# Latent (remote) attention weighing produced already transposed, with its normalisation split from the local one

A Trainium2 kernel in raw Bass, reviewed for correctness before it was run.

## The reference

~~~python
import numpy as np
import jax
import jax.numpy as jnp
def _softmax(x, axis=-1):
    return jax.nn.softmax(x, axis=axis)
def _gelu(x):
    return jax.nn.gelu(x, approximate=True)
def _silu(x):
    return jax.nn.silu(x)
def _sigmoid(x):
    return jax.nn.sigmoid(x)
def _layernorm(x, axis=-1, eps=1e-05):
    m = jnp.mean(x, axis=axis, keepdims=True)
    v = jnp.var(x, axis=axis, keepdims=True)
    return (x - m) / jnp.sqrt(v + eps)
def _scatter_add(tgt, idx, src, axis=0):
    return tgt.at[idx].add(src)
def _segment_sum(src, seg, n):
    return jax.ops.segment_sum(src, seg, n)
kernel_name = 'mk_seq_postln_d1_jaxref_r8_0e5d3e'
def setup_inputs(seed: int=0):
    np.random.seed(seed)
    _w = jnp.asarray
    def _L0_attn_setup():
        import jax, jax.numpy as jnp
        import numpy as np
        D_MODEL = 128
        N_HEADS = 16
        LATENT_HEADS = 8
        LATENT_DIM = 64
        N_LATENTS = 64
        WINDOW = 32
        HEAD_DIM = D_MODEL // N_HEADS
        LAT_HD = LATENT_DIM // LATENT_HEADS
        B, S = (2, 512)
        def _pool_to_latents(x):
            Bx, Sx, C = x.shape
            chunk = max(1, Sx // N_LATENTS)
            return x.reshape(Bx, N_LATENTS, chunk, C).mean(axis=2)
        def _local_window_attn(Q, K, V):
            Bx, H, Sx, D = Q.shape
            W = WINDOW
            nb = Sx // W
            Qb = Q.reshape(Bx, H, nb, W, D)
            Kp = jnp.pad(K, ((0, 0), (0, 0), (W, 0), (0, 0))).reshape(Bx, H, nb + 1, W, D)
            Vp = jnp.pad(V, ((0, 0), (0, 0), (W, 0), (0, 0))).reshape(Bx, H, nb + 1, W, D)
            Kw = jnp.concatenate([Kp[:, :, :-1], Kp[:, :, 1:]], axis=3)
            Vw = jnp.concatenate([Vp[:, :, :-1], Vp[:, :, 1:]], axis=3)
            i = jnp.arange(W)[:, None]
            j = jnp.arange(2 * W)[None, :]
            base = (j > i) & (j <= i + W)
            blk0 = (jnp.arange(nb) > 0)[:, None, None] | (j >= W)[None, :, :]
            mask = base[None, :, :] & blk0
            sc = jnp.einsum('bhnid,bhnjd->bhnij', Qb, Kw) / np.sqrt(D).astype(np.float32)
            sc = jnp.where(mask[None, None], sc, -jnp.inf)
            p = jax.nn.softmax(sc, axis=-1)
            out = jnp.einsum('bhnij,bhnjd->bhnid', p, Vw)
            return out.reshape(Bx, H, Sx, D)
        key = jax.random.key(seed)
        ks = jax.random.split(key, 11)
        std = 0.02
        w = lambda k, shp: jax.random.normal(k, shp, jnp.float32) * std
        return {'x': jax.random.normal(ks[0], (B, S, D_MODEL), jnp.float32), 'wq': w(ks[1], (D_MODEL, D_MODEL)), 'wk': w(ks[2], (D_MODEL, D_MODEL)), 'wv': w(ks[3], (D_MODEL, D_MODEL)), 'wgq': w(ks[4], (D_MODEL, LATENT_DIM)), 'wgk': w(ks[5], (D_MODEL, LATENT_DIM)), 'wgv': w(ks[6], (D_MODEL, LATENT_DIM)), 'r_out_w': w(ks[7], (LATENT_DIM, D_MODEL)), 'gate_local_w': w(ks[8], (N_HEADS, HEAD_DIM)), 'gate_remote_w': w(ks[9], (N_HEADS, HEAD_DIM)), 'w_out': w(ks[10], (D_MODEL, D_MODEL))}
    _L0_attn_in = _L0_attn_setup()
    def _L0_ffn_setup():
        import jax, jax.numpy as jnp
        import numpy as np
        HIDDEN = 128
        NUM_EXPERTS = 8
        TOP_K = 2
        B, S = (2, 256)
        key = jax.random.key(seed)
        k1, k2, k3, k4, k5 = jax.random.split(key, 5)
        d, dff, E = (HIDDEN, 4 * HIDDEN, NUM_EXPERTS)
        x = jax.random.normal(k1, (B, S, d), dtype=jnp.float32)
        W1 = jax.random.normal(k2, (E, d, dff), dtype=jnp.float32) * (1.0 / np.sqrt(d))
        b1 = jax.random.normal(k3, (E, dff), dtype=jnp.float32) * 0.01
        W2 = jax.random.normal(k4, (E, dff, d), dtype=jnp.float32) * (1.0 / np.sqrt(dff))
        b2 = jax.random.normal(k5, (E, d), dtype=jnp.float32) * 0.01
        return {'x': x, 'W1': W1, 'b1': b1, 'W2': W2, 'b2': b2}
    _L0_ffn_in = _L0_ffn_setup()
    _d = {'L0_attn_x': _L0_attn_in['x'], 'L0_attn_wq': _L0_attn_in['wq'], 'L0_attn_wk': _L0_attn_in['wk'], 'L0_attn_wv': _L0_attn_in['wv'], 'L0_attn_wgq': _L0_attn_in['wgq'], 'L0_attn_wgk': _L0_attn_in['wgk'], 'L0_attn_wgv': _L0_attn_in['wgv'], 'L0_attn_r_out_w': _L0_attn_in['r_out_w'], 'L0_attn_gate_local_w': _L0_attn_in['gate_local_w'], 'L0_attn_gate_remote_w': _L0_attn_in['gate_remote_w'], 'L0_attn_w_out': _L0_attn_in['w_out'], 'L0_ffn_W1': _L0_ffn_in['W1'], 'L0_ffn_b1': _L0_ffn_in['b1'], 'L0_ffn_W2': _L0_ffn_in['W2'], 'L0_ffn_b2': _L0_ffn_in['b2']}
    _x0 = _d['L0_attn_x']
    _d['L0_attn_x'] = jax.random.normal(jax.random.fold_in(jax.random.key(seed), 1), (4, 512, 128), dtype=_x0.dtype)
    del _x0
    return _d
def reference(L0_attn_x, L0_attn_wq, L0_attn_wk, L0_attn_wv, L0_attn_wgq, L0_attn_wgk, L0_attn_wgv, L0_attn_r_out_w, L0_attn_gate_local_w, L0_attn_gate_remote_w, L0_attn_w_out, L0_ffn_W1, L0_ffn_b1, L0_ffn_W2, L0_ffn_b2):
    def _L0_attn_ref(x, wq, wk, wv, wgq, wgk, wgv, r_out_w, gate_local_w, gate_remote_w, w_out):
        import jax, jax.numpy as jnp
        import numpy as np
        D_MODEL = 128
        N_HEADS = 16
        LATENT_HEADS = 8
        LATENT_DIM = 64
        N_LATENTS = 64
        WINDOW = 32
        HEAD_DIM = D_MODEL // N_HEADS
        LAT_HD = LATENT_DIM // LATENT_HEADS
        B, S = (2, 512)
        def _pool_to_latents(x):
            Bx, Sx, C = x.shape
            chunk = max(1, Sx // N_LATENTS)
            return x.reshape(Bx, N_LATENTS, chunk, C).mean(axis=2)
        def _local_window_attn(Q, K, V):
            Bx, H, Sx, D = Q.shape
            W = WINDOW
            nb = Sx // W
            Qb = Q.reshape(Bx, H, nb, W, D)
            Kp = jnp.pad(K, ((0, 0), (0, 0), (W, 0), (0, 0))).reshape(Bx, H, nb + 1, W, D)
            Vp = jnp.pad(V, ((0, 0), (0, 0), (W, 0), (0, 0))).reshape(Bx, H, nb + 1, W, D)
            Kw = jnp.concatenate([Kp[:, :, :-1], Kp[:, :, 1:]], axis=3)
            Vw = jnp.concatenate([Vp[:, :, :-1], Vp[:, :, 1:]], axis=3)
            i = jnp.arange(W)[:, None]
            j = jnp.arange(2 * W)[None, :]
            base = (j > i) & (j <= i + W)
            blk0 = (jnp.arange(nb) > 0)[:, None, None] | (j >= W)[None, :, :]
            mask = base[None, :, :] & blk0
            sc = jnp.einsum('bhnid,bhnjd->bhnij', Qb, Kw) / np.sqrt(D).astype(np.float32)
            sc = jnp.where(mask[None, None], sc, -jnp.inf)
            p = jax.nn.softmax(sc, axis=-1)
            out = jnp.einsum('bhnij,bhnjd->bhnid', p, Vw)
            return out.reshape(Bx, H, Sx, D)
        Bx, Sx, _ = x.shape
        chunk = max(1, Sx // N_LATENTS)
        Q = (x @ wq).reshape(Bx, Sx, N_HEADS, HEAD_DIM).transpose(0, 2, 1, 3)
        K = (x @ wk).reshape(Bx, Sx, N_HEADS, HEAD_DIM).transpose(0, 2, 1, 3)
        V = (x @ wv).reshape(Bx, Sx, N_HEADS, HEAD_DIM).transpose(0, 2, 1, 3)
        local = _local_window_attn(Q, K, V)
        GQ = (x @ wgq).reshape(Bx, Sx, LATENT_HEADS, LAT_HD).transpose(0, 2, 1, 3)
        GK = _pool_to_latents(x @ wgk).reshape(Bx, N_LATENTS, LATENT_HEADS, LAT_HD).transpose(0, 2, 1, 3)
        GV = _pool_to_latents(x @ wgv).reshape(Bx, N_LATENTS, LATENT_HEADS, LAT_HD).transpose(0, 2, 1, 3)
        lsc = jnp.einsum('bhsd,bhnd->bhsn', GQ, GK) / np.sqrt(LAT_HD).astype(np.float32)
        lmask = jnp.arange(N_LATENTS)[None, :] <= (jnp.arange(Sx) // chunk)[:, None]
        lsc = jnp.where(lmask[None, None], lsc, -jnp.inf)
        lp = jax.nn.softmax(lsc, axis=-1)
        rem = jnp.einsum('bhsn,bhnd->bhsd', lp, GV)
        rem = rem.transpose(0, 2, 1, 3).reshape(Bx, Sx, LATENT_DIM) @ r_out_w
        rem = rem.reshape(Bx, Sx, N_HEADS, HEAD_DIM).transpose(0, 2, 1, 3)
        gl = jax.nn.sigmoid(jnp.einsum('bhsd,hd->bhs', Q, gate_local_w))[..., None]
        gr = jax.nn.sigmoid(jnp.einsum('bhsd,hd->bhs', Q, gate_remote_w))[..., None]
        out = gl * local + gr * rem
        out = out.transpose(0, 2, 1, 3).reshape(Bx, Sx, D_MODEL)
        return out @ w_out
    def _L0_ffn_ref(x, W1, b1, W2, b2):
        import jax, jax.numpy as jnp
        import numpy as np
        HIDDEN = 128
        NUM_EXPERTS = 8
        TOP_K = 2
        B, S = (2, 256)
        Bm, Sm, d = x.shape
        E = W1.shape[0]
        x_flat = x.reshape(-1, d)
        h = jnp.mod(x_flat[:, :TOP_K].sum(axis=1).astype(jnp.int32), E)
        sel = jnp.stack([h, jnp.mod(h + 1, E)], axis=1)
        def step(acc, params):
            e, W1e, b1e, W2e, b2e = params
            w = jnp.any(sel == e, axis=1).astype(x.dtype) / TOP_K
            y = jnp.maximum(x_flat @ W1e + b1e, 0.0) @ W2e + b2e
            return (acc + w[:, None] * y, None)
        init = jnp.zeros_like(x_flat)
        out_flat, _ = jax.lax.scan(step, init, (jnp.arange(E), W1, b1, W2, b2))
        return out_flat.reshape(Bm, Sm, d)
    x = L0_attn_x
    x = _layernorm(x + _L0_attn_ref(x, L0_attn_wq, L0_attn_wk, L0_attn_wv, L0_attn_wgq, L0_attn_wgk, L0_attn_wgv, L0_attn_r_out_w, L0_attn_gate_local_w, L0_attn_gate_remote_w, L0_attn_w_out), axis=-1)
    x = _layernorm(x + _L0_ffn_ref(x, L0_ffn_W1, L0_ffn_b1, L0_ffn_W2, L0_ffn_b2), axis=-1)
    return x
_drawn_inputs = setup_inputs
def setup_inputs(seed=0):
    import zlib
    import numpy as np
    out = dict(_drawn_inputs(seed))
    spreads = {}
    factors = {'L0_attn_wq': 8.0,
     'L0_attn_wk': 7.371,
     'L0_attn_wv': 3.114,
     'L0_attn_wgq': 8.0,
     'L0_attn_wgk': 8.0,
     'L0_attn_wgv': 7.367,
     'L0_attn_r_out_w': 7.57,
     'L0_attn_gate_local_w': 8.0,
     'L0_attn_gate_remote_w': 8.0,
     'L0_attn_w_out': 2.752,
     'L0_ffn_b1': 8.0,
     'L0_ffn_b2': 8.0}
    for name, (base, spread) in spreads.items():
        noise = np.random.default_rng([zlib.crc32(name.encode()), seed]).standard_normal(out[name].shape)
        drawn = base * np.exp(spread * noise) if base else spread * noise
        out[name] = jnp.asarray(drawn.astype(out[name].dtype))
    for name, factor in factors.items():
        out[name] = (out[name] * factor).astype(out[name].dtype)
    return out
~~~

## The kernel before

This version passed the check below.

Parts that the change does not touch are left out, as marked.

~~~python
from contextlib import ExitStack
import concourse.bass as bass
from concourse import mybir
ALU = mybir.AluOpType
ACT = mybir.ActivationFunctionType
AX = mybir.AxisListType
F32 = mybir.dt.float32
BF16 = mybir.dt.bfloat16
I32 = mybir.dt.int32
U32 = mybir.dt.uint32
P = 128
NEG = -1.0e30
ROUND = 12582912.0
def bass_windowed_latent_attention_hash_moe(
    nc, x, wq, wk, wv, wgq, wgk, wgv, r_out_w, gate_l, gate_r, w_out, W1, b1, W2, b2, out, seg,
):
    NB, S, D = x.shape
    H, HD = gate_l.shape
    LD = wgq.shape[1]
    LH = LD // HD
    W = 32
    NL = 64
    CH = S // NL
    LB = P // CH
    GO = 2 * P
    VG = W * 2 + 2 * 16
    E, _, F = W1.shape
    FC = F // P
    KT_ = S // P
    T = NB * KT_
    BLK = P // W
    HP = H // 2
    LP = LH // 2
    PW = 2 * HD + 2
    SCALE = float(HD) ** -0.5
    EPS = 1e-5
    SEG = seg.shape[0] // E
    BA = FC // 2
    XW = D + 1
    EARLY = T - KT_
    FULL = (EARLY * P - E * (P - 1) + P - 1) // P
    HEAD = FULL - 1
    WR = 3
    SLOTS = T + E + 1
    with ExitStack() as ctx:
        def sb(name, shape, dt=F32):
            return ctx.enter_context(nc.sbuf_tensor(name, shape, dt))
        def bank(name, dt=F32):
            return ctx.enter_context(nc.psum_tensor(name, [P, 512], dt))
        def sem(name):
            return ctx.enter_context(nc.semaphore(name))
        x_tok = sb("x_tok", [P, T, D])
        wq_s, wk_s, wv_s, wout_s = (sb(n, [P, P]) for n in ("wq_s", "wk_s", "wv_s", "wout_s"))
        wgq_s, wgk_s = (sb(n, [P, P]) for n in ("wgq_s", "wgk_s"))
        wgv_s = sb("wgv_s", [P, LD])
        rout_s = sb("rout_s", [P, P])
        gcol = sb("gcol", [P, 2])
        ident = sb("ident", [P, P])
        warm = sb("warm", [1, 1])
        half = sb("half", [P, 2])
# ... lines 61 to 65 left out
        neg64 = sb("neg64", [P, NL])
        headmask = sb("headmask", [P, LD])
        xT = sb("xT", [P, 2, W + S])
        KT = sb("KT", [P, 2, S])
        QT = sb("QT", [P, 2, S])
        Kx = sb("Kx", [P, 2, 4, W + S])
        xp = sb("xp", [P, 2, NL])
        xph = sb("xph", [P, KT_, LH, LB])
        GQT = sb("GQT", [P, 2, S])
        GKs = sb("GKs", [P, 2, NL])
        GKx = sb("GKx", [P, 2, KT_, LH, LB])
        GVr = sb("GVr", [P, KT_ * LD])
        GVx = sb("GVx", [P, 2, KT_, LP, PW])
        wqT = sb("wqT", [P, P])
        wvg = sb("wvg", [P, 2, D // 2 + 2 * H])
        gex = sb("gex", [P, 2, 2 * H])
        gat = sb("gat", [P, KT_, 2 * H])
        Vx = sb("Vx", [P, 2, BLK, HP, PW])
        Pr = sb("Pr", [P, 2, 3, 512])
        PTs = sb("PTs", [P, 3, 4, P])
        mx = sb("mx", [P, 3, 8], BF16)
        minus = sb("minus", [P, P], BF16)
        rs = sb("rs", [P, 2, HP + LP, 2])
        grs = sb("grs", [P, 2, H])
        loc = sb("loc", [P, 2, D])
        rem = sb("rem", [P, 2, P])
        remT = sb("remT", [P, P])
        att0 = sb("att0", [P, D])
        att = sb("att", [P, D])
        attT = sb("attT", [P, P])
        y = sb("y", [P, 2, D])
        st = sb("st", [P, 2, 6])
        mv = sb("mv", [P, 2, 2])
        rstd = sb("rstd", [P, 2, 1])
        x1 = sb("x1", [P, T, XW])
        before = sb("before", [P, P], BF16)
        ones = sb("ones", [P, P], BF16)
        eint = sb("eint", [P, 3 * E], I32)
# ... lines 104 to 116 left out
        Z = E
# ... lines 118 to 148 left out
        y2 = sb("y2", [P, FULL, D])
        st2 = sb("st2", [P, 6])
        mv2 = sb("mv2", [P, FULL, 2])
        rstd2 = sb("rstd2", [P, FULL])
        yo = sb("yo", [P, FULL, D])
        idx = sb("idx", [P, 1], U32)
        bS = [ctx.enter_context(nc.psum_tensor(f"bS{j}", [P, 1024], F32)) for j in range(2)]
        own = [bS[j][:].rearrange("p (z c) -> p z c", c=256)[:, 0:4:3, :] for j in range(2)]
        bT = bank("bT")
        bV = bank("bV")
        bJ = bank("bJ")
        bL = bank("bL")
        rT, rM, aT, wO = (bL[:, i * P:(i + 1) * P] for i in range(4))
        bA, bB, bX, bY, bC = bS[0][:, 0:512], bS[0][:, 512:1024], bS[1][:, 0:512], bV, bT
        x_in = [sem(f"x_in{b}") for b in range(NB)]
        wk_in, wq_in, wgq_in, wg_in, wv_in, wo_in, g_in = (
            sem(n) for n in ("wk_in", "wq_in", "wgq_in", "wg_in", "wv_in", "wo_in", "g_in"))
        gmat_ok = sem("gmat_ok")
        ident_ok = sem("ident_ok")
        heads_ok = sem("heads_ok")
        masks_ok = sem("masks_ok")
        vconst_ok = sem("vconst_ok")
        pj_ready = sem("pj_ready")
        pj_free = sem("pj_free")
        kx_done = sem("kx_done")
# ... lines 174 to 176 left out
        gates_ok = sem("gates_ok")
        wv_ok = sem("wv_ok")
        scores, maxed, shifted, exped = ([sem(f"{n}_{j}") for j in ("a", "b", "l")]
                                         for n in ("scores", "maxed", "shifted", "exped"))
        minus_ok = sem("minus_ok")
        rows_ok = sem("rows_ok")
        neg64_ok = sem("neg64_ok")
        latent_ok = sem("latent_ok")
        turned = sem("turned")
        turned_out = sem("turned_out")
        pv_done = sem("pv_done")
        normed = sem("normed")
        remT_up = sem("remT_up")
        remT_out = sem("remT_out")
        rem_up = sem("rem_up")
        gated = sem("gated")
        attT_up = sem("attT_up")
        attT_out = sem("attT_out")
        proj_up = sem("proj_up")
        summed = sem("summed")
        stats = sem("stats")
        ln_done = sem("ln_done")
        dve_step = sem("dve_step")
        pool_step = sem("pool_step")
        stored = sem("stored")
        marked = sem("marked")
# ... lines 203 to 274 left out
        def _(sp):
# ... lines 276 to 288 left out
            sp.dma_start(seg.rearrange("(e s) w -> s e w", e=E)[0:P, :, :],
                         padrows[:].unsqueeze(1).to_broadcast([P, E, XW])).then_inc(padded, 16)
            for t in range(T):
                sp.wait_ge(exped[1], t + 1)
# ... lines 293 to 345 left out
        def _(pool):
            count = [0]
            def link(ins):
                count[0] += 1
                ins.then_inc(pool_step, 1)
                pool.wait_ge(pool_step, count[0])
            def keep(v, base, pattern, mult, fill=0.0):
                link(nc.gpsimd.affine_select(out=v, in_=v, compare_op=ALU.is_ge, fill=fill, base=base,
                                             pattern=pattern, channel_multiplier=mult))
# ... lines 355 to 360 left out
            nc.gpsimd.affine_select(out=neg4[0:W, :, :], in_=neg4[0:W, :, :], compare_op=ALU.is_ge, fill=NEG, base=W,
                                    pattern=[[0, 2], [-1, 2 * W]], channel_multiplier=1).then_inc(masks_ok, 1)
            link(nc.gpsimd.memset(neg64[LD:, :], 0.0))
            nc.gpsimd.affine_select(out=neg64[LD:, :], in_=neg64[LD:, :], compare_op=ALU.is_ge, fill=NEG, base=0,
                                    pattern=[[-1, NL]], channel_multiplier=1).then_inc(neg64_ok, 1)
            pool.wait_ge(neg64_ok, 1)
            nc.gpsimd.memset(half[:, 0:1], -0.5)
            nc.gpsimd.memset(half[:, 1:2], EPS)
            link(nc.gpsimd.memset(blk16[:], 1.0))
            keep(blk16[:], 0, [[-HD, H]], 1)
            keep(blk16[:], HD - 1, [[HD, H]], -1)
            link(nc.gpsimd.tensor_tensor(slot4[:], blk16[:, 0:4], blk16[:, 4:8], ALU.add))
            link(nc.gpsimd.tensor_tensor(slot4[:], slot4[:], blk16[:, 8:12], ALU.add))
            nc.gpsimd.tensor_tensor(slot4[:], slot4[:], blk16[:, 12:16], ALU.add).then_inc(heads_ok, 1)
            def latent_constants():
                link(nc.gpsimd.memset(headmask[:], 1.0 / CH))
                keep(headmask[:], 0, [[-LB, LH], [0, HD]], 1)
                keep(headmask[:], LB - 1, [[LB, LH], [0, HD]], -1)
            def negated_identity():
                link(nc.gpsimd.memset(minus[:], 0.0))
                nc.gpsimd.affine_select(out=minus[:], in_=minus[:], compare_op=ALU.not_equal, fill=-1.0, base=0,
                                        pattern=[[-1, P]], channel_multiplier=1).then_inc(minus_ok, 1)
            def latent_counts():
                link(nc.gpsimd.tensor_scalar(
                    GVx[:, :, :, :, 2 * HD:].rearrange("p q m a c -> p (q m) a c"),
                    headmask[:].rearrange("p (a c d) -> p a c d", c=2, d=HD)[:, :, :, 0].unsqueeze(1).to_broadcast(
                        [P, 2 * KT_, LP, 2]), float(CH), None, ALU.mult))
            def routing_constants():
                nc.gpsimd.memset(ones[:], 1.0)
                link(nc.gpsimd.memset(before[:], 1.0))
                keep(before[:], -1, [[1, P]], -1)
                link(nc.gpsimd.memset(padrows[:], 0.0))
                nc.gpsimd.iota(padrows[:, D:XW].bitcast(I32), pattern=[[0, 1]], base=T * P,
                               channel_multiplier=0).then_inc(pad_ok, 1)
                link(nc.gpsimd.iota(eint[:, 0:E], pattern=[[SEG, E]], base=P, channel_multiplier=0))
                link(nc.gpsimd.iota(eint[:, E:2 * E], pattern=[[1, E]], base=-3 * E, channel_multiplier=0))
                link(nc.gpsimd.iota(eint[:, 2 * E:], pattern=[[1, E]], base=0, channel_multiplier=0))
                link(nc.gpsimd.tensor_copy(efl[:], eint[:]))
                link(nc.gpsimd.tensor_copy(nextrow[:], efl[:, 0:E]))
# ... lines 400 to 403 left out
            def gate_columns():
                pool.wait_ge(g_in, 32)
                for q in range(2):
                    nc.gpsimd.tensor_scalar(gmat[:, q * H:(q + 1) * H], blk16[:], gcol[:, q:q + 1], None,
                                            ALU.mult).then_inc(gmat_ok, 1)
            def expand_k(t):
                b, k = divmod(t, KT_)
# ... lines 411 to 414 left out
            def expand_gk(b):
                pool.wait_ge(pj_free, pj[("G", b)] + 1)
                q = b % 2
                for m in (slice(0, 1), slice(1, KT_)):
                    n = m.stop - m.start
                    nc.gpsimd.tensor_tensor(
                        GKx[0:LD, q, m, :, :],
                        GKs[0:LD, q, m.start * LB:m.stop * LB].rearrange("p (m l) -> p m l", l=LB).unsqueeze(2).to_broadcast(
                            [LD, n, LH, LB]),
                        blk16[0:LD, 0:LH].unsqueeze(1).unsqueeze(3).to_broadcast([LD, n, LH, LB]),
                        ALU.mult).then_inc(gk_done, 1)
                nc.gpsimd.tensor_tensor(
                    GVx[:, q, :, :, 0:2 * HD],
                    GVr[:].rearrange("p (m a c) -> p m a c", m=KT_, a=LP),
                    headmask[:].rearrange("p (a c) -> p a c", a=LP).unsqueeze(1).to_broadcast([P, KT_, LP, 2 * HD]),
                    ALU.mult).then_inc(gv_done, 1)
            def layernorm(t):
                q = t % 2
                pool.wait_ge(stats, t + 1)
                link(nc.gpsimd.tensor_scalar(rstd[:, q, :], mv[:, q, 1:2], EPS, None, ALU.add))
                ins = nc.gpsimd.tensor_tensor(rstd[:, q, :], rstd[:, q, :], half[:, 0:1], ALU.pow)
                if t == T - 1:
                    ins.then_inc(rstd_ok, 1)
                    return
                link(ins)
                nc.gpsimd.tensor_scalar(x1[:, t, 0:D], y[:, q, :], mv[:, q, 0:1], rstd[:, q, :],
                                        ALU.subtract, ALU.mult).then_inc(ln_done, 1)
            def scatter(c, rows, done):
                pool.wait_ge(placed, c + 1)
                if c == 0:
                    pool.wait_ge(padded, 16)
                for t in rows:
                    pool.wait_ge(ln_done, t + 1)
                    nc.gpsimd.indirect_dma_start(seg, bass.IndirectOffsetOnAxis(ap=pos[:, t:t + 1], axis=0),
                                                 x1[:, t, :], None).then_inc(done, 16)
            latent_constants()
            gate_columns()
# ... lines 452 to 483 left out
            def deviation(k):
# ... lines 485 to 488 left out
                nc.gpsimd.tensor_tensor(rstd2[:, s:s + 1], rstd2[:, s:s + 1], half[:, 0:1], ALU.pow).then_inc(rs_ok, 1)
            def store(k, at):
                pool.wait_ge(out_in, k * 16)
                nc.gpsimd.tensor_copy(idx[:], at.bitcast(U32)).then_inc(idx_ok, 1)
                pool.wait_ge(table_ok, 1)
                pool.wait_ge(idx_ok, k + 1)
# ... lines 495 to 500 left out
            for j in range(HEAD):
# ... lines 502 to 505 left out
                nc.gpsimd.indirect_dma_start(
                    rows_out, bass.IndirectOffsetOnAxis(ap=xrow[:, j * XW + D:(j + 1) * XW].bitcast(U32), axis=0),
                    yo[:, j, :], None, bounds_check=T * P - 1, oob_is_err=False).then_inc(out_in, 16)
            deviation(HEAD)
            pool.wait_ge(full_in[HEAD], 16)
# ... lines 511 to 521 left out
        def _(act):
            act.dma_start(wk_s[:], wk).then_inc(wk_in, 16)
            act.dma_start(wq_s[:], wq).then_inc(wq_in, 16)
            def take(use):
                kind, n = use
                act.wait_ge(pj_ready, pj[use] + 1)
                q = n % 2
                src = early_bank.get(use, bJ)
# ... lines 530 to 543 left out
                elif kind == "R":
                    if n >= 1:
                        act.wait_ge(placed, n)
                    m = (len(chunks[n]) + 1) * E
                    i = nc.scalar.copy(ranks[:].rearrange("p k e -> p (k e)")[:, 0:m], bJ[:, 0:m])
                elif kind == "V":
                    if n >= 2:
                        act.wait_ge(pv_done, 3 * (n - 1))
                    for c in range(2):
                        h = slice(64 * c, 64 * c + 64)
# ... lines 554 to 558 left out
                    if n >= 2:
                        act.wait_ge(gates_ok, n - 1)
                    i = nc.scalar.activation(gex[:, q, :], bJ[:, GO:GO + 2 * H], ACT.Exp, scale=-1.0)
                else:
                    if n >= 1:
                        act.wait_ge(gk_done, 2 * n)
                        act.wait_ge(gv_done, n)
                    nc.scalar.mul(GKs[:, q, :], src[:, 0:NL], 1.0 / CH)
                    i = nc.scalar.copy(GVr[:], src[:, NL:NL + KT_ * LD])
                i.then_inc(pj_free, 1)
            def exp(t, j):
                k = t % KT_
                act.wait_ge(shifted[j], t + 1)
                if j == 0:
                    act.wait_ge(shifted[2], t + 1)
                if j == 2:
                    act.wait_ge(shifted[0], t + 1)
                if t >= 2:
                    act.wait_ge(turned, 3 * (t - 2) + j + 1)
                if j < 2:
                    nc.scalar.activation(Pr[:, t % 2, j, :].rearrange("p (z c) -> p z c", z=2), own[j], ACT.Exp,
# ... lines 580 to 584 left out
            def turned_copy(t, j):
                u = 3 * t + j
                act.wait_ge(turned, u + 1)
                if t >= 1:
                    act.wait_ge(pv_done, u - 2)
                m = 4 if j < 2 else t % KT_ + 1
                nc.scalar.copy(PTs[:, j, 0:m, :],
                               bT[:, 0:m * P].rearrange("p (c q) -> p c q", c=m)).then_inc(turned_out, 1)
            act.wait_ge(ident_ok, 1)
            nc.scalar.activation(warm[:], ident[0:1, 0:1], ACT.Exp)
            act.wait_ge(vconst_ok, 1)
            for use in first_uses + early_uses:
                take(use)
            def relus(dst, src, k, sem_up, bias_of, n, begin=0):
                act.wait_ge(sem_up, k + 1)
                for c in range(begin, n):
                    nc.scalar.activation(dst[:, c, :], src[:, c * P:(c + 1) * P], ACT.Relu,
                                         bias=bias_of(c)).then_inc(relu, 1)
            def columns_copy(k):
                act.wait_ge(xT_up, k + 1)
                nc.scalar.copy(xsT[:], bX[:, 0:P]).then_inc(xT_out, 1)
            for t in range(T + 3):
                if t >= 3:
                    act.wait_ge(attT_up, t - 2)
                    nc.scalar.copy(attT[:], aT).then_inc(attT_out, 1)
                for j in range(2):
                    if 1 <= t <= T:
                        turned_copy(t - 1, j)
                if t == T - 1:
                    take(("R", NB - 2))
                if t < T:
                    take(("V", t))
                if 2 <= t < T + 2:
                    act.wait_ge(remT_up, t - 1)
                    nc.scalar.copy(remT[:], rT).then_inc(remT_out, 1)
                if t == T + 1:
                    columns_copy(0)
                if 1 <= t <= T:
                    turned_copy(t - 1, 2)
                if t < T:
                    exp(t, 0)
                for use in behind_latent(t):
                    take(use)
                if t < T:
                    exp(t, 2)
                    exp(t, 1)
                for use in behind_remote(t) + behind_weighing(t):
                    take(use)
            act.wait_ge(b1x_ok, 1)
            def bias_full(j, s):
                return lambda c: b1x[:, j, s * FC + c:s * FC + c + 1]
            relus(ha, bA, 0, up_a, bias_full(0, 0), FC)
            for j in range(FULL):
                if j + 1 < FULL:
                    columns_copy(j + 1)
                if j + 1 < FULL:
                    relus(hb, bB, j, up_b, bias_full(j, 1), FC)
                    relus(ha, bA, j + 1, up_a, bias_full(j + 1, 0), FC)
                    act.wait_ge(down, j + 1)
                    nc.scalar.copy(fsum[:, j, :], bY[:, 0:D]).then_inc(f_out, 1)
            relus(hb, bB, HEAD, up_b, bias_full(HEAD, 1), BA)
            columns_copy(FULL)
# ... lines 647 to 650 left out
            for e in range(E):
                first += load_table(act, tile_table[:, 0, :], [e + 1], table_ok, T + E, FULL)
                with act.Fori(first[e], first[e + 1]) as k:
                    relus(ha, bA, k, up_a, bias_of(e), FC)
                    relus(hb, bB, k, up_b, bias_of((e + 1) % E), BA)
        @block.vector
        def _(dve):
            count = [0]
            def link(ins):
                count[0] += 1
                ins.then_inc(dve_step, 1)
                dve.wait_ge(dve_step, count[0])
            nc.vector.memset(xT[:, :, 0:W], 0.0)
            nc.vector.memset(Kx[:, :, :, 0:W], 0.0)
            for v in (wgq_s[:, LD:], wgk_s[:, LD:], rout_s[LD:, :], rem[:, :, LD:]):
                nc.vector.memset(v, 0.0)
            nc.vector.memset(tiles[:], 0.0)
            nc.vector.memset(full[:], 0.0)
            link(nc.vector.memset(Vx[:], 0.0))
            for c in range(2):
                h = slice(64 * c, 64 * c + 64)
                last = nc.vector.memset(Vx[h, :, :, :, 2 * HD + c:2 * HD + c + 1], 1.0)
            last.then_inc(vconst_ok, 1)
            dve.wait_ge(ident_ok, 1)
            for g in range(BLK):
                nc.vector.tensor_copy(ident4[g * W:(g + 1) * W, :],
                                      ident[g * W:(g + 1) * W, g * W:(g + 1) * W]).then_inc(rows_ok, 1)
            dve.wait_ge(masks_ok, 1)
            for g in range(1, BLK):
                nc.vector.tensor_copy(neg4[g * W:(g + 1) * W, :, :], neg4[0:W, :, :]).then_inc(rows_ok, 1)
            def latent_masks(q):
                nc.vector.tensor_copy(GQT[LD:, q, :].rearrange("p (n c) -> p n c", c=CH),
                                      ident[LD:, LD:].unsqueeze(2).to_broadcast([LD, NL, CH])).then_inc(latent_ok, 1)
                nc.vector.tensor_copy(
                    GKx[LD:, q, :, :, :],
                    neg64[LD:, :].rearrange("p (m l) -> p m l", l=LB).unsqueeze(2).to_broadcast(
                        [LD, KT_, LH, LB])).then_inc(latent_ok, 1)
            dve.wait_ge(neg64_ok, 1)
            latent_masks(0)
            dve.wait_ge(wv_in, 16)
            for c in range(2):
                nc.vector.tensor_copy(wvg[:, c, 0:2 * W].rearrange("p (a d) -> p a d", d=HD),
                                      wv_s[:].rearrange("p (a c d) -> p a c d", c=2, d=HD)[:, :, c, :]).then_inc(wv_ok, 1)
            def pooled(b):
                dve.wait_ge(pj_free, pj[("xT", b)] + 1)
                link(nc.vector.tensor_reduce(xp[:, b % 2, :], xT[:, b % 2, W:].rearrange("p (n c) -> p n c", c=CH),
                                             AX.X, ALU.add))
                if b >= 1:
                    dve.wait_ge(pj_ready, pj[("G", b - 1)] + 1)
                nc.vector.tensor_copy(xph[:], xp[:, b % 2, :].rearrange("p (m l) -> p m l", l=LB).unsqueeze(2)
                                      .to_broadcast([P, KT_, LH, LB])).then_inc(xp_done, 1)
            def gates(t):
                dve.wait_ge(pj_free, pj[("V", t)] + 1)
                g = gat[:, t % KT_, :]
                link(nc.vector.tensor_scalar(g, gex[:, t % 2, :], 1.0, None, ALU.add))
                nc.vector.reciprocal(g, g).then_inc(gates_ok, 1)
            def largest(t, j):
                dve.wait_ge(scores[j], t + 1)
# ... lines 709 to 711 left out
                    dve.wait_ge(shifted[j], t)
                if j < 2:
                    nc.vector.tensor_reduce(mx[:, j, :].rearrange("p (z h) -> p z h", z=2),
                                            own[j].rearrange("p z (h k) -> p z h k", h=4),
                                            AX.X, ALU.max).then_inc(maxed[j], 1)
                else:
                    n = (t % KT_ + 1) * P
                    nc.vector.tensor_reduce(mx[:, j, :],
                                            bS[0][:, 256:256 + n].rearrange("p (m h l) -> p h m l", h=LH, l=LB),
                                            AX.XY, ALU.max).then_inc(maxed[j], 1)
            def normalise(t):
                q, b, k = t % 2, t // KT_, t % KT_
                dve.wait_ge(pv_done, 3 * t + 3)
                dve.wait_ge(gates_ok, t + 1)
                pv = bV[:, 0:(HP + LP) * PW].rearrange("p (a c) -> p a c", c=PW)
                link(nc.vector.reciprocal(rs[:, q, :, :], pv[:, :, 2 * HD:]))
                link(nc.vector.tensor_tensor(grs[:, q, :], rs[:, q, 0:HP, :].rearrange("p a c -> p (a c)"),
                                             gat[:, k, 0:H], ALU.mult))
                nc.vector.tensor_tensor(
                    loc[:, q, :].rearrange("p (a c d) -> p a c d", c=2, d=HD),
                    pv[:, 0:HP, 0:2 * HD].rearrange("p a (c d) -> p a c d", c=2),
                    grs[:, q, :].rearrange("p (a c) -> p a c", c=2).unsqueeze(3).to_broadcast([P, HP, 2, HD]), ALU.mult)
                nc.vector.tensor_tensor(
                    rem[:, q, 0:LD].rearrange("p (a c d) -> p a c d", c=2, d=HD),
                    pv[:, HP:, 0:2 * HD].rearrange("p a (c d) -> p a c d", c=2),
                    rs[:, q, HP:, :].unsqueeze(3).to_broadcast([P, LP, 2, HD]), ALU.mult).then_inc(normed, 1)
            def gate(t):
                q, b, k = t % 2, t // KT_, t % KT_
                dve.wait_ge(rem_up, t + 1)
                if t >= 1:
                    dve.wait_ge(attT_up, t)
                link(nc.vector.tensor_tensor(
                    att0[:].rearrange("p (h d) -> p h d", d=HD), rM.rearrange("p (h d) -> p h d", d=HD),
                    gat[:, k, H:].unsqueeze(2).to_broadcast([P, H, HD]), ALU.mult))
                nc.vector.tensor_tensor(att[:], att0[:], loc[:, q, :], ALU.add).then_inc(gated, 1)
            def residual(t):
                q = t % 2
                dve.wait_ge(proj_up, t + 1)
                if t >= 2:
                    dve.wait_ge(ln_done, t - 1)
                ins = nc.vector.tensor_tensor(y[:, q, :], wO, x_tok[:, t, :], ALU.add)
                ins.then_inc(summed, 1)
                dve.wait_ge(summed, t + 1)
                link(nc.vector.bn_stats(st[:, q, :], y[:, q, :]))
                nc.vector.bn_aggr(mv[:, q, :], st[:, q, :]).then_inc(stats, 1)
# ... lines 757 to 833 left out
            def count_tiles():
# ... lines 835 to 840 left out
                link(nc.vector.tensor_scalar(m[:, Z + 1:], m[:, Z + 1:], ROUND, -ROUND, ALU.add, ALU.add))
                link(nc.vector.tensor_scalar(n[:, Z + 1:], m[:, Z + 1:], 1.0, None, ALU.max))
                link(nc.vector.memset(n[:, Z:Z + 1], float(FULL)))
                starts = running([n, m, tiles[:, 2, :]])[:, Z:]
                nc.vector.tensor_scalar(tile_table[:, 1, :], starts, -1.0, None, ALU.add)
                link(nc.vector.tensor_copy(tile_table[:, 0, :], starts))
                dve.sem_inc(table_ok, 1)
# ... lines 848 to 853 left out
            for t in range(T + 3):
                b, k = divmod(t, KT_)
                if 2 <= t < T + 2:
                    normalise(t - 2)
                if t == T - 1:
                    mark(NB - 2)
                if t == T:
                    upto = full_tiles()
                    full_rows(upto)
                if t < T:
                    largest(t, 2)
                    largest(t, 0)
                if t >= 3:
                    residual(t - 3)
                if t < T:
                    largest(t, 1)
                    if k == 1 and b + 1 < NB:
                        pooled(b + 1)
                    if t == T - 1:
                        place(NB - 2)
                    gates(t)
                if t == T:
                    full_biases()
                if 2 <= t < T + 2:
                    gate(t - 2)
# ... lines 879 to 884 left out
            nc.vector.tensor_scalar(x1[:, T - 1, 0:D], y[:, q, :], mv[:, q, 0:1], rstd[:, q, :],
                                    ALU.subtract, ALU.mult).then_inc(ln_done, 1)
            mark(NB - 1)
            place(NB - 1)
# ... lines 889 to 894 left out
            def moments(k, s, xk):
                dve.wait_ge(biased, k + 1)
                nc.vector.scalar_tensor_tensor(y2[:, s, :], ysum[:], 0.5, xk, ALU.mult, ALU.add).then_inc(y_ok, 1)
                dve.wait_ge(y_ok, k + 1)
                nc.vector.bn_stats(st2[:], y2[:, s, :]).then_inc(bn1, 1)
# ... lines 900 to 905 left out
            def finish(s):
                nc.vector.tensor_scalar(yo[:, s, :], y2[:, s, :], mv2[:, s, 0:1], rstd2[:, s:s + 1],
                                        ALU.subtract, ALU.mult).then_inc(yo_ok, 1)
            def column_copy(k):
                dve.wait_ge(xT_up, k + 1)
# ... lines 911 to 950 left out
        def _(pe):
# ... lines 952 to 1086 left out
            def turn(t, j):
# ... lines 1088 to 1091 left out
                for c in range(4 if j < 2 else t % KT_ + 1):
                    last = nc.tensor.transpose(bT[:, c * P:(c + 1) * P], Pr[:, t % 2, j, c * P:(c + 1) * P], ident[:])
                last.then_inc(turned, 1)
            def weigh(t, j):
                u, q = 3 * t + j, t % 2
                pe.wait_ge(turned_out, u + 1)
                if j == 0:
                    pe.wait_ge(pj_free, pj[("V", t)] + 1)
                    if t >= 1:
                        pe.wait_ge(normed, t)
                if j < 2:
                    for c in range(4):
                        a = 4 * j + c
                        for i in range(BLK):
                            last = mm(bV[i * W:(i + 1) * W, a * PW:(a + 1) * PW], PTs[:, j, c, i * W:(i + 1) * W],
                                      Vx[:, q, i, a, :], start=True, stop=True)
                else:
                    b, k = divmod(t, KT_)
                    if k == 0:
                        pe.wait_ge(gv_done, b + 1)
                    for c in range(k + 1):
                        last = mm(bV[:, HP * PW:(HP + LP) * PW], PTs[:, j, c, :],
                                  GVx[:, b % 2, c, :, :].rearrange("p a w -> p (a w)"), start=(c == 0), stop=(c == k))
                last.then_inc(pv_done, 1)
            def rank_last():
                n = NB - 1
                pe.wait_ge(marked, n + 1)
                pe.wait_ge(placed, n)
                oh = onehot[:].rearrange("p k e -> p (k e)")
                mm(bJ[:, 0:KT_ * E], before[:], oh, start=True, stop=False, skip_group_check=True)
                for i in range(1, KT_ + 1):
                    last = mm(bJ[:, i * E:(KT_ + 1) * E], ones[:], oh[:, 0:(KT_ + 1 - i) * E], start=False,
                              stop=(i == KT_), skip_group_check=True)
                last.then_inc(ranked, 1)
            def columns(k):
                if isinstance(k, int) and k < FULL:
                    pe.wait_ge(full_in[k], 16)
                    if k >= 1:
                        pe.wait_ge(xT_out, k)
                    nc.tensor.transpose(bX[:, 0:P], xrow[:, k * XW:k * XW + D], ident[:]).then_inc(xT_up, 1)
                else:
                    pe.wait_ge(tile_in, k * 16 + 16)
                    pe.wait_ge(xT_out, k)
                    nc.tensor.transpose(bX[:, 0:P], xs[:], ident[:]).then_inc(xT_up, 1)
            def up(bank_of, k, w, done):
                pe.wait_ge(xT_out, k + 1)
                for c in range(FC):
                    last = mm(bank_of(c)[:, c * P:(c + 1) * P], w[:, c * P:(c + 1) * P], xsT[:], start=True, stop=True)
                last.then_inc(done, 1)
            w2f = w2_s[:].rearrange("p e c d -> p (e c d)")
# ... lines 1142 to 1164 left out
            for t in range(T + 3):
# ... lines 1166 to 1179 left out
                if t >= 3:
                    pe.wait_ge(gated, t - 2)
                    nc.tensor.transpose(aT, att[:], ident[:]).then_inc(attT_up, 1)
                if t < T:
                    score_rows(t)
# ... lines 1185 to 1188 left out
                if t >= 3:
                    pe.wait_ge(attT_out, t - 2)
                    mm(wO, attT[:], wout_s[:], start=True, stop=True).then_inc(proj_up, 1)
                if 1 <= t <= T:
                    turn(t - 1, 1)
                    if t == T:
                        idle_turns(3)
                    weigh(t - 1, 0)
                if t == T - 1:
                    fill(("R", NB - 2))
                if 1 <= t < T:
                    fill(("V", t))
                if 1 <= t <= T:
                    weigh(t - 1, 1)
                if t == T + 1:
                    idle_turns(2)
                if 2 <= t < T + 2:
                    pe.wait_ge(normed, t - 1)
                    if t >= 3:
                        pe.wait_ge(summed, t - 2)
                    nc.tensor.transpose(rT, rem[:, t % 2, :], ident[:]).then_inc(remT_up, 1)
                if t == T + 1:
                    columns(0)
                if 1 <= t <= T:
                    turn(t - 1, 2)
                if t < T:
                    take_off(t, 2)
                    take_off(t, 0)
                for use in behind_latent(t):
                    fill(use)
                if t < T:
                    take_off(t, 1)
                if 2 <= t < T + 2:
                    if t == 2:
                        pe.wait_ge(wo_in, 32)
                    if t == T:
                        idle_turns(2)
                    pe.wait_ge(remT_out, t - 1)
                    mm(rM, remT[:], rout_s[:], start=True, stop=True).then_inc(rem_up, 1)
                for use in behind_remote(t):
                    fill(use)
                if 1 <= t <= T:
                    weigh(t - 1, 2)
                for use in behind_weighing(t):
                    fill(use)
            first = [FULL]
            def more_experts(js):
                experts.extend(load_table(pe, full_table[:, 0, :], js, full_ok, E - 1))
            def more_tiles(es):
                first.extend(load_table(pe, tile_table[:, 0, :], es, table_ok, T + E, FULL))
# ... lines 1239 to 1283 left out
_INS = ["L0_attn_x", "L0_attn_wq", "L0_attn_wk", "L0_attn_wv", "L0_attn_wgq", "L0_attn_wgk", "L0_attn_wgv",
        "L0_attn_r_out_w", "L0_attn_gate_local_w", "L0_attn_gate_remote_w", "L0_attn_w_out",
        "L0_ffn_W1", "L0_ffn_b1", "L0_ffn_W2", "L0_ffn_b2"]
def kernel(**inputs):
# ... lines 1288 to 1293 left out
    for name in _INS:
        a = _np.ascontiguousarray(inputs[name])
        arrays[f"in_{name}"] = a
        args.append(nc.dram_tensor(f"in_{name}", a.shape, _mybir.dt.from_np(a.dtype), kind="ExternalInput").ap())
    shape = inputs["L0_attn_x"].shape
    args.append(nc.dram_tensor("out0", shape, F32, kind="ExternalOutput").ap())
    n = shape[0] * shape[1]
    experts = inputs["L0_ffn_W1"].shape[0]
    args.append(nc.dram_tensor("groups", (experts * (n + P), P + 1), F32, kind="Internal").ap())
# ... lines 1303 to 1306 left out
~~~

## The change

The latent value product is turned round. The expanded values and replicated per-head counts become the stationary operand, so PSUM receives 64 rows of numerators over 64 rows of denominators, already in the layout that the `r_out_w` projection needs. This removes a TensorE transpose, a ScalarE copy and two semaphores per token tile. VectorE normalises the local heads as soon as their two weighings are done, and a second step divides the remote rows straight into `remT`.

~~~diff
--- before.py
+++ after.py
@@ -74,9 +74,9 @@
         GQT = sb("GQT", [P, 2, S])
         GKs = sb("GKs", [P, 2, NL])
         GKx = sb("GKx", [P, 2, KT_, LH, LB])
         GVr = sb("GVr", [P, KT_ * LD])
-        GVx = sb("GVx", [P, 2, KT_, LP, PW])
+        GVx = sb("GVx", [P, 2, KT_, 2 * LD])
         wqT = sb("wqT", [P, P])
         wvg = sb("wvg", [P, 2, D // 2 + 2 * H])
         gex = sb("gex", [P, 2, 2 * H])
         gat = sb("gat", [P, KT_, 2 * H])
@@ -84,12 +84,12 @@
         Pr = sb("Pr", [P, 2, 3, 512])
         PTs = sb("PTs", [P, 3, 4, P])
         mx = sb("mx", [P, 3, 8], BF16)
         minus = sb("minus", [P, P], BF16)
-        rs = sb("rs", [P, 2, HP + LP, 2])
+        rs = sb("rs", [P, 2, HP, 2])
+        rden = sb("rden", [LD, P])
         grs = sb("grs", [P, 2, H])
         loc = sb("loc", [P, 2, D])
-        rem = sb("rem", [P, 2, P])
         remT = sb("remT", [P, P])
         att0 = sb("att0", [P, D])
         att = sb("att", [P, D])
         attT = sb("attT", [P, P])
@@ -157,9 +157,9 @@
         bT = bank("bT")
         bV = bank("bV")
         bJ = bank("bJ")
         bL = bank("bL")
-        rT, rM, aT, wO = (bL[:, i * P:(i + 1) * P] for i in range(4))
+        rM, aT, wO = (bL[:, i * P:(i + 1) * P] for i in range(1, 4))
         bA, bB, bX, bY, bC = bS[0][:, 0:512], bS[0][:, 512:1024], bS[1][:, 0:512], bV, bT
         x_in = [sem(f"x_in{b}") for b in range(NB)]
         wk_in, wq_in, wgq_in, wg_in, wv_in, wo_in, g_in = (
             sem(n) for n in ("wk_in", "wq_in", "wgq_in", "wg_in", "wv_in", "wo_in", "g_in"))
@@ -185,10 +185,8 @@
         turned = sem("turned")
         turned_out = sem("turned_out")
         pv_done = sem("pv_done")
         normed = sem("normed")
-        remT_up = sem("remT_up")
-        remT_out = sem("remT_out")
         rem_up = sem("rem_up")
         gated = sem("gated")
         attT_up = sem("attT_up")
         attT_out = sem("attT_out")
@@ -381,11 +379,10 @@
                 nc.gpsimd.affine_select(out=minus[:], in_=minus[:], compare_op=ALU.not_equal, fill=-1.0, base=0,
                                         pattern=[[-1, P]], channel_multiplier=1).then_inc(minus_ok, 1)
             def latent_counts():
                 link(nc.gpsimd.tensor_scalar(
-                    GVx[:, :, :, :, 2 * HD:].rearrange("p q m a c -> p (q m) a c"),
-                    headmask[:].rearrange("p (a c d) -> p a c d", c=2, d=HD)[:, :, :, 0].unsqueeze(1).to_broadcast(
-                        [P, 2 * KT_, LP, 2]), float(CH), None, ALU.mult))
+                    GVx[:, :, :, LD:].rearrange("p q m c -> p (q m) c"),
+                    headmask[:].unsqueeze(1).to_broadcast([P, 2 * KT_, LD]), float(CH), None, ALU.mult))
             def routing_constants():
                 nc.gpsimd.memset(ones[:], 1.0)
                 link(nc.gpsimd.memset(before[:], 1.0))
                 keep(before[:], -1, [[1, P]], -1)
@@ -423,11 +420,11 @@
                             [LD, n, LH, LB]),
                         blk16[0:LD, 0:LH].unsqueeze(1).unsqueeze(3).to_broadcast([LD, n, LH, LB]),
                         ALU.mult).then_inc(gk_done, 1)
                 nc.gpsimd.tensor_tensor(
-                    GVx[:, q, :, :, 0:2 * HD],
-                    GVr[:].rearrange("p (m a c) -> p m a c", m=KT_, a=LP),
-                    headmask[:].rearrange("p (a c) -> p a c", a=LP).unsqueeze(1).to_broadcast([P, KT_, LP, 2 * HD]),
+                    GVx[:, q, :, 0:LD],
+                    GVr[:].rearrange("p (m c) -> p m c", m=KT_),
+                    headmask[:].unsqueeze(1).to_broadcast([P, KT_, LD]),
                     ALU.mult).then_inc(gv_done, 1)
             def layernorm(t):
                 q = t % 2
                 pool.wait_ge(stats, t + 1)
@@ -613,11 +610,8 @@
                 if t == T - 1:
                     take(("R", NB - 2))
                 if t < T:
                     take(("V", t))
-                if 2 <= t < T + 2:
-                    act.wait_ge(remT_up, t - 1)
-                    nc.scalar.copy(remT[:], rT).then_inc(remT_out, 1)
                 if t == T + 1:
                     columns_copy(0)
                 if 1 <= t <= T:
                     turned_copy(t - 1, 2)
@@ -661,9 +655,9 @@
                 ins.then_inc(dve_step, 1)
                 dve.wait_ge(dve_step, count[0])
             nc.vector.memset(xT[:, :, 0:W], 0.0)
             nc.vector.memset(Kx[:, :, :, 0:W], 0.0)
-            for v in (wgq_s[:, LD:], wgk_s[:, LD:], rout_s[LD:, :], rem[:, :, LD:]):
+            for v in (wgq_s[:, LD:], wgk_s[:, LD:], rout_s[LD:, :], remT[LD:, :]):
                 nc.vector.memset(v, 0.0)
             nc.vector.memset(tiles[:], 0.0)
             nc.vector.memset(full[:], 0.0)
             link(nc.vector.memset(Vx[:], 0.0))
@@ -720,22 +714,25 @@
                                             bS[0][:, 256:256 + n].rearrange("p (m h l) -> p h m l", h=LH, l=LB),
                                             AX.XY, ALU.max).then_inc(maxed[j], 1)
             def normalise(t):
                 q, b, k = t % 2, t // KT_, t % KT_
-                dve.wait_ge(pv_done, 3 * t + 3)
+                dve.wait_ge(pv_done, 3 * t + 2)
                 dve.wait_ge(gates_ok, t + 1)
-                pv = bV[:, 0:(HP + LP) * PW].rearrange("p (a c) -> p a c", c=PW)
+                pv = bV[:, 0:HP * PW].rearrange("p (a c) -> p a c", c=PW)
                 link(nc.vector.reciprocal(rs[:, q, :, :], pv[:, :, 2 * HD:]))
-                link(nc.vector.tensor_tensor(grs[:, q, :], rs[:, q, 0:HP, :].rearrange("p a c -> p (a c)"),
+                link(nc.vector.tensor_tensor(grs[:, q, :], rs[:, q, :, :].rearrange("p a c -> p (a c)"),
                                              gat[:, k, 0:H], ALU.mult))
                 nc.vector.tensor_tensor(
                     loc[:, q, :].rearrange("p (a c d) -> p a c d", c=2, d=HD),
-                    pv[:, 0:HP, 0:2 * HD].rearrange("p a (c d) -> p a c d", c=2),
+                    pv[:, :, 0:2 * HD].rearrange("p a (c d) -> p a c d", c=2),
                     grs[:, q, :].rearrange("p (a c) -> p a c", c=2).unsqueeze(3).to_broadcast([P, HP, 2, HD]), ALU.mult)
-                nc.vector.tensor_tensor(
-                    rem[:, q, 0:LD].rearrange("p (a c d) -> p a c d", c=2, d=HD),
-                    pv[:, HP:, 0:2 * HD].rearrange("p a (c d) -> p a c d", c=2),
-                    rs[:, q, HP:, :].unsqueeze(3).to_broadcast([P, LP, 2, HD]), ALU.mult).then_inc(normed, 1)
+            def normalise_remote(t):
+                at = HP * PW
+                dve.wait_ge(pv_done, 3 * t + 3)
+                if t >= 1:
+                    dve.wait_ge(rem_up, t)
+                link(nc.vector.reciprocal(rden[:], bV[LD:, at:at + P]))
+                nc.vector.tensor_tensor(remT[0:LD, :], bV[0:LD, at:at + P], rden[:], ALU.mult).then_inc(normed, 1)
             def gate(t):
                 q, b, k = t % 2, t // KT_, t % KT_
                 dve.wait_ge(rem_up, t + 1)
                 if t >= 1:
@@ -862,8 +859,10 @@
                     full_rows(upto)
                 if t < T:
                     largest(t, 2)
                     largest(t, 0)
+                if 2 <= t < T + 2:
+                    normalise_remote(t - 2)
                 if t >= 3:
                     residual(t - 3)
                 if t < T:
                     largest(t, 1)
@@ -1109,10 +1108,10 @@
                     b, k = divmod(t, KT_)
                     if k == 0:
                         pe.wait_ge(gv_done, b + 1)
                     for c in range(k + 1):
-                        last = mm(bV[:, HP * PW:(HP + LP) * PW], PTs[:, j, c, :],
-                                  GVx[:, b % 2, c, :, :].rearrange("p a w -> p (a w)"), start=(c == 0), stop=(c == k))
+                        last = mm(bV[:, HP * PW:HP * PW + P], GVx[:, b % 2, c, :], PTs[:, j, c, :],
+                                  start=(c == 0), stop=(c == k))
                 last.then_inc(pv_done, 1)
             def rank_last():
                 n = NB - 1
                 pe.wait_ge(marked, n + 1)
@@ -1201,13 +1200,8 @@
                 if 1 <= t <= T:
                     weigh(t - 1, 1)
                 if t == T + 1:
                     idle_turns(2)
-                if 2 <= t < T + 2:
-                    pe.wait_ge(normed, t - 1)
-                    if t >= 3:
-                        pe.wait_ge(summed, t - 2)
-                    nc.tensor.transpose(rT, rem[:, t % 2, :], ident[:]).then_inc(remT_up, 1)
                 if t == T + 1:
                     columns(0)
                 if 1 <= t <= T:
                     turn(t - 1, 2)
@@ -1222,9 +1216,11 @@
                     if t == 2:
                         pe.wait_ge(wo_in, 32)
                     if t == T:
                         idle_turns(2)
-                    pe.wait_ge(remT_out, t - 1)
+                    pe.wait_ge(normed, t - 1)
+                    if t >= 3:
+                        pe.wait_ge(summed, t - 2)
                     mm(rM, remT[:], rout_s[:], start=True, stop=True).then_inc(rem_up, 1)
                 for use in behind_remote(t):
                     fill(use)
                 if 1 <= t <= T:
~~~

## The check

The check is the build for the chip, then a run in the instruction-level simulator with its race detector on. The run must end, and the outputs must be finite and agree with the reference within bounds. The ways it can end:

A. it passes
B. a data race: two accesses to the same memory (SBUF, PSUM or DRAM) that nothing orders, a PSUM bank conflict among them
C. a semaphore race: a wait that different increments can meet, or an increment or clear that is not ordered with a wait and can change what the wait sees
D. deadlock or hang: instructions wait on each other for ever, whether the build finds the cycle, the simulator stops, or the run times out
E. NaN or inf turns up in an output or on the way
F. wrong values: finite, but they differ from the reference by more than the check allows
G. a read of memory that was never written or still holds another tile's data, or an access out of bounds
H. the build refuses the kernel: no space, an operand or instruction that the hardware rules do not allow, or a check of the builder such as low-precision accumulation
I. the chip stops the program with an error

## The review, before the run

**PSUM bank `bV`: least trust.** Local sums occupy columns 0:144 (`HP * PW` = 8·18). The remote product now occupies 144:272. Both lie in the same 2 KiB bank, and both span all four quadrants.

- Writer: PE in trip t runs `weigh(t - 1, 0)`, `weigh(t - 1, 1)`, `mm(rM, ...)`, then `weigh(t - 1, 2)`.
- Reader: DVE runs `normalise(t - 1)` at the head of its trip t+1.
- Old order: `dve.wait_ge(pv_done, 3 * t + 3)`, so all three weighings of that tile had finished before DVE touched the bank.
- New order: `dve.wait_ge(pv_done, 3 * t + 2)`, which is met after `weigh(.., 1)`.

Take tile 3 (k = 3). `normalise(3)` waits for pv_done ≥ 11, and the four accumulating matmuls of `weigh(3, 2)` only raise it to 12. The DVE work just before is `gate(2)`, which needs rem_up ≥ 3. PE signals that from `mm(rM, ...)` in trip 4, ahead of `weigh(3, 2)`.

`gates_ok` is DVE's own semaphore. `weigh(.., 2)` waits only for `turned_out`, and for `gv_done` when k is 0. No shown wait orders either access before the other. The reciprocal and the `loc` product read `bV[:, 0:144]` while PE may be writing `bV[:, 144:272]`.

The columns are disjoint, but the Trainium skill's page "PSUM — Partial Sum Buffer" makes bank × quadrant the unit of collision, disjoint columns included. The rest of the kernel follows that rule. `pe.wait_ge(summed, t - 2)` guards `rM` against a read of `wO`, other columns of `bL`. `exp` for j = 0 also waits on `shifted[2]`. Only this new pair lacks such a guard.

**Next use of `bV`.** `weigh(t, 0)` waits normed ≥ t. That increment now comes from `normalise_remote(t-1)`, after both sets of reads. Safe.

**Deadlock.** `weigh(t-1, 0)` needs normed ≥ t-1. That now sits behind `largest(t, 2)` and `largest(t, 0)`. Those need `score_rows(t)`, which PE issues earlier in the same trip. `normalise_remote(t-2)` needs pv_done ≥ 3(t-2)+3 and rem_up ≥ t-2, both from PE trip t-1. At t = T, `full_tiles` and `full_rows` now run before it; they concern earlier batches. No cycle found.

**Counts.** pv_done rises three per tile. normed and rem_up rise one per tile, T in all, and the last waits ask for T. The deleted semaphores have no remaining shown user.

**`remT` and `rden`.** `normalise_remote(t)` waits rem_up ≥ t, so PE has finished reading the previous `remT`. That also implies the previous reader of `rden` is done. The reciprocal is linked before its use. Rows 64:128 of `remT` are zeroed once and never rewritten, and the same rows of `rout_s` are zero.

**`bL`.** `mm(rM, ...)` takes over the `summed` wait from the removed transpose. `gated` and `attT_out` cover the remaining accesses. Safe.

**Shapes and layout.**
- `GVx[:, b % 2, c, :]` is [128 keys, 128], and `PTs[:, j, c, :]` is [128 keys, 128 queries]. The output is [128, 128], 512 bytes per partition.
- Value column h·8+d matches `headmask`, and the count half is headmask·8 = 1 on the matching head. Row h·8+d therefore meets its own head's denominator in row 64+h·8+d.
- The reciprocal reads partitions 64:128 and writes 0:64. The product has one PSUM input and one SBUF input, both starting at partition 0. Legal.

**Accumulation bits.** The remote group starts at c = 0 and runs without another `start` in the bank between. Clearing bits leaves the local data in place.

**Numerics and reads.** Latent 0 is visible to every query, so denominators are positive. `latent_counts` and `gv_done` cover all of `GVx`. SBUF grows by roughly 1.2 KiB per partition.

Chances: A 0.15, B 0.73, C 0.02, D 0.03, E 0.01, F 0.02, G 0.01, H 0.02, I 0.01.

Forecast: B.

## The result

The version failed with a data race.

~~~text
PsumBankConflict: PSUM bank conflict (core 0): DVE READ(bV) and the earlier PE WRITE(bV) both use PSUM bank 5, partitions 0-31, and nothing orders them: the earlier instruction is PE instruction #184 and engine DVE is only synchronized with PE instructions through #176. Two engines may not access one 2048-byte PSUM bank within the same 32-partition quadrant at the same time, reads included and whether or not their bytes overlap (here partitions 0-127 on PE and 0-127 on DVE): the bank is one single-ported RAM per partition and the hardware does not arbitrate. On trn2 the NEFF runs to completion and NRT reports TRAINIUM_NC_ERROR_TYPE_PSUM_COLLISION (NRT_EXEC_COMPLETED_WITH_ERR, code 1004), a colliding read can return corrupted data and a colliding Activation or DVE write is mostly dropped; measured for every pairing of a PE write, an Activation read or write and a DVE read or write in one block, clean across quadrants and across banks. Order the two with a semaphore wait, or put them on different banks. (neuron-cc's scheduler fences such pairs, in a pass concourse does not run; Tile serializes the accesses to each PSUM bank.)
Prior Instruction I-3885 :  PE Matmult wait:S[gv_done]>=1 out=[dt.float32@bV_set+144:[[512, 128], [1, 128]]] in=[dt.float32@PTs_set+1024:[[1536, 128], [1, 128]], dt.float32@GVx_set:[[1024, 128], [1, 128]]] start_tensor_calc=True stop_tensor_calc=True tile_size=(128, 128) tile_position=(0, 0)  update:S[pv_done]++1
Current Instruction I-2258 : DVE Reciprocal wait:S[gates_ok]>=1 out=[dt.float32@rs_set:[[32, 128], [1, 16]]] in=[dt.float32@bV_set+16:[[512, 128], [18, 8], [1, 2]]]  update:S[dve_step]++1
~~~

## The repair

A later version passed the same check. Against the failing version:

~~~diff
--- before.py
+++ after.py
@@ -709,19 +709,19 @@
                                             own[j].rearrange("p z (h k) -> p z h k", h=4),
                                             AX.X, ALU.max).then_inc(maxed[j], 1)
                 else:
                     n = (t % KT_ + 1) * P
                     nc.vector.tensor_reduce(mx[:, j, :],
                                             bS[0][:, 256:256 + n].rearrange("p (m h l) -> p h m l", h=LH, l=LB),
                                             AX.XY, ALU.max).then_inc(maxed[j], 1)
             def normalise(t):
                 q, b, k = t % 2, t // KT_, t % KT_
-                dve.wait_ge(pv_done, 3 * t + 2)
+                dve.wait_ge(pv_done, 3 * t + 3)
                 dve.wait_ge(gates_ok, t + 1)
                 pv = bV[:, 0:HP * PW].rearrange("p (a c) -> p a c", c=PW)
                 link(nc.vector.reciprocal(rs[:, q, :, :], pv[:, :, 2 * HD:]))
                 link(nc.vector.tensor_tensor(grs[:, q, :], rs[:, q, :, :].rearrange("p a c -> p (a c)"),
                                              gat[:, k, 0:H], ALU.mult))
                 nc.vector.tensor_tensor(
                     loc[:, q, :].rearrange("p (a c d) -> p a c d", c=2, d=HD),
                     pv[:, :, 0:2 * HD].rearrange("p a (c d) -> p a c d", c=2),
                     grs[:, q, :].rearrange("p (a c) -> p a c", c=2).unsqueeze(3).to_broadcast([P, HP, 2, HD]), ALU.mult)
~~~

## Why

**The fault.** Two lines cause it together.

- `normalise` now waits `dve.wait_ge(pv_done, 3 * t + 2)`.
- `weigh(t, 2)` still writes the same bank: `mm(bV[:, HP * PW:HP * PW + P], GVx[:, b % 2, c, :], PTs[:, j, c, :],`.

The local sums fill columns 0:144 of `bV` and the remote product fills 144:272. Both lie in one 2 KiB bank on all 128 partitions. Of the three `pv_done` increments per tile, `3 * t + 2` is met once `weigh(t, 1)` ends. It says nothing of `weigh(t, 2)`.

**The message.** The PE instruction writes `bV_set+144`, reads `PTs_set+1024` (slot j = 2 of three slots of 512 elements) and waits `gv_done` >= 1. It has both `start_tensor_calc` and `stop_tensor_calc` set. Those details fit `weigh(0, 2)`, whose loop has one matmul because k = 0. It raises `pv_done` to 3.

The DVE instruction is the reciprocal of `normalise(0)`. It waits `gates_ok` >= 1, reads eight pairs of columns from `bV_set+16` at step 18, and writes `rs` slot 0.

By the loops, PE issues `weigh(0, 2)` near the end of its trip 1. DVE issues `normalise(0)` at the head of its trip 2, needing `pv_done` of only 2. In PE's trip 1, `weigh(0, 1)` comes first. The transpose for slot 2, the `take_off` calls and any fills stand between it and `weigh(0, 2)`. That agrees with the tool's statement that DVE is synchronised with PE through #176 while the write is #184. Which instruction #176 is cannot be counted out, since parts of the PE program are left out.

Nothing else joins the two. DVE's waits in trip 1 include `scores`, `shifted`, `pj_free` and, in `pooled(1)`, `pj_ready`. The fills behind the last two are partly left out, but the tool puts all the PE work that DVE is ordered after at #176 or earlier, before the write. `gates_ok` is raised by DVE itself.

**The repair.** One line changes: `dve.wait_ge(pv_done, 3 * t + 3)`. The third increment sits on the last matmul of `weigh(t, 2)`, and matmuls finish in program order, so every write of the tile into `bV` has landed before the first DVE read. The other side was already closed: `weigh(t + 1, 0)` waits `normed` >= t + 1, which comes from the last instruction of `normalise_remote(t)`. For these weighings PE and DVE therefore own the bank in turn.

This cures the fault, because it adds the missing order instead of hiding the access. That the later version passed shows that the transposed product, `rden`, the zeroed tail of `remT` and the moved `summed` wait were not at fault.

The price is the early start of the local normalisation. The equal wait inside `normalise_remote` is now redundant, since DVE has already passed it in `normalise` of the same tile.

**Another bank.** The tool also offers "put them on different banks". That is not easy here: `bS` takes four banks and `bT`, `bV`, `bJ` and `bL` take one each, which is all eight. The slot freed by `rT` lies in `bL`, where DVE reads `rM` and `wO`, so moving the product there would need its own ordering. Not run.

**Not settled.** The tool printed one conflict, and the run does not show later tiles. The `loc` product has the same exposure by the code. The report is about missing order and does not show how often the two would meet in time.

## On a chip

Yes, if the two instructions overlap in time: the Trainium skill's page "PSUM — Partial Sum Buffer" and the tool message both say that a PE write and a DVE read in one bank and quadrant are not arbitrated, that the run ends with code 1004, and that the read can return wrong data. Here that could corrupt the local denominators or the local sums. How often the overlap would occur is not shown.

## The review in hindsight

The forecast and the cause were right. The deciding step was to treat the lowered threshold as a change of bank ownership: `3 * t + 2` is met after `weigh(.., 1)`, while `weigh(.., 2)` still writes the bank. The review then applied the unit bank × quadrant although "The columns are disjoint".

It also looked for an indirect order through `gate`, `rem_up` and `gates_ok` before concluding, which is the step that rules out an accidental guard.

Its example, tile 3, was sound but later than needed. Tile 0 is exposed in the same way with a single matmul, and that is the tile the tool reported. The sentence "Only this new pair lacks such a guard" was a claim about the whole kernel, wider than the listing could prove. The later version, which passed with this one wait changed, supports it.

## What to carry to other kernels

When one wait on a multi-step counter is lowered so that a reader can start earlier, list every write that the old threshold covered and ask which of them share a PSUM bank with the read. Disjoint columns do not help: a PE write and a DVE read in one bank and 32-partition quadrant need a semaphore between them. When a PSUM consumer is split so that its first half may run while the second half's data is still being written, check whether the two halves' data share a bank and quadrant.
